# A change to a kernel

A Trainium2 kernel in raw Bass. Each change is traced through the code before it is run; then its result is given, and at the end why.

## The inputs

From the reference program:

~~~python
kernel_name = 'mk_sandwich_d1_jaxref_r2_a587f1'
~~~

The reference program's inputs, by name, type and shape:

~~~text
L0_attn_x: float32 [2, 8192, 512]
L0_attn_W_alpha_w: float32 [512, 512]
L0_attn_W_alpha_b: float32 [512]
L0_attn_W_B_w: float32 [512, 512]
L0_attn_W_B_b: float32 [512]
L0_attn_W_C_w: float32 [512, 512]
L0_attn_W_C_b: float32 [512]
L0_attn_D_param: float32 [512]
L0_attn_ln_w: float32 [512]
L0_attn_ln_b: float32 [512]
L0_ffn_weight: float32 [512, 512]
~~~

## The kernel

This version passes the check below. Parts that the changes do not touch are left out, as marked.

~~~python
from contextlib import ExitStack
import numpy as np
import concourse.bass as bass
from concourse import mybir
ALU = mybir.AluOpType
ACT = mybir.ActivationFunctionType
F32 = mybir.dt.float32
F16 = mybir.dt.float16
AX_X = mybir.AxisListType.X
RMAX = bass.bass_isa.ReduceOp.max
P = 128
EPS = 1e-5
ROUND = 1.5 * 2.0 ** 23
TINY = 1e-30
W_TOP = 2.0 ** 14
N_SCALE = 2.0 ** 11
Z_SCALE = 2.0 ** 10
H_TOP = 2.0 ** 15
LAG_N = 1
LAG_T1 = 2
LAG_D = 4
LAG_AU = 5
LAG_SPLIT = 6
LAG_Y = 9
LAG_Z = 10
LAG_Q = 11
LAG_F = 12
ROUND_BEATS = 16
def gated_scan_ternary_block(nc, x, Wa, ba, WB, bB, WC, bC, D, lw, lb, FW, ident, signs, out):
    B, T, DM = x.shape
    C = DM // P
    G = 4
    TILES = B * T // P
    GT = G * P
    assert B == 2 and C == 4 and DM == 512 and T % (2 * GT) == 0 and C == G
    assert TILES % ROUND_BEATS == 0
    SQ = float(np.sqrt(DM))
    HAD = float(np.float32(1.0 / np.sqrt(DM)))
    XS, DXS, OS, SS = ROUND_BEATS, 8, 4, 16
    with ExitStack() as ctx:
        def sb(name, shape, dt=F32):
            return ctx.enter_context(nc.sbuf_tensor(name, shape, dt))
        def bank(name):
            return ctx.enter_context(nc.psum_tensor(name, [P, DM], F32))
        def sem(name):
            return ctx.enter_context(nc.semaphore(name))
        WaT = sb("WaT", [P, 2, C, DM], F16)
        WBT = sb("WBT", [P, 2, C, DM], F16)
        WCT = sb("WCT", [P, 2, C, DM], F16)
# ... lines 50 to 52 left out
        I128 = sb("I128", [P, P])
        I16 = sb("I16", [P, P], F16)
        ones = sb("ones", [P, P])
        Dbc = sb("Dbc", [P, DM])
# ... lines 57 to 99 left out
        Wa_raw, WB_raw = hf[:, 0, :, :], hf[:, 1, :, :]
        Wa_l, WB_l = xt[:, XS - 2 * C:XS - C, :], xt[:, XS - C:XS, :]
        WC_raw = sb("WC_raw", [P, C, DM])
        FW_raw = sb("FW_raw", [P, C, DM])
        WC_s = WB_l
        lwb = ob[:, 0, :]
        lbb = ob[:, 1, :]
        junk = ob[:, 3, :]
        cols = sb("cols", [P, 24, C])
# ... lines 109 to 112 left out
        TA, TB, AL, UU, YY, XH, FF, TS = [bank(n) for n in ("TA", "TB", "AL", "UU", "YY", "XH", "FF", "TS")]
        turns = (TS, FF)
        TQ = TS[:, 0:DM // 2].bitcast(F16)
        x_loaded = [sem(f"x_loaded{n}") for n in range(XS)]
        stored = [sem(f"stored{n}") for n in range(OS)]
        wa_loaded = [sem(f"wa_loaded{j}") for j in range(C)]
        wb_loaded = [sem(f"wb_loaded{j}") for j in range(C)]
        (row_loaded, d_loaded, wc_loaded, fw_loaded, memset_done,
         prep_v, wl_done, w_scaled, w_turned, w_hi, w_lo, squares_done, norms_done, top_done, wc_hi,
         bnx_done, aggx_done, tx_done, powx_done, nbx_done, r1_done, er_done, gr_done, n1_done,
         T1_done, hi1_done, lo1_done, AL_done, U_done, sig_done, uev_done, scan_done,
         hhi_done, hlo_done, dx_done, db_done, Y_done, yev_done, bny_done, aggy_done, ty_done, powfy_done,
         x1_done, bnz_done, cy_done, aggz_done, tz_done, powz_done, nbz_done, z_done,
         bf1_done, bf2_done, T2_done, hi2_done, lo2_done, XH_done, amax_done, step_done,
         recip_done, q_done, q16_done, T3_done, qT_done, F_done, fev_done, bnf_done, aggf_done, tf_done,
         nbf_done, fin_done, final_done) = [sem(n) for n in (
            "row_loaded", "d_loaded", "wc_loaded", "fw_loaded", "memset_done",
            "prep_v", "wl_done", "w_scaled", "w_turned", "w_hi", "w_lo", "squares_done", "norms_done", "top_done", "wc_hi",
            "bnx_done", "aggx_done", "tx_done", "powx_done", "nbx_done", "r1_done", "er_done", "gr_done", "n1_done",
            "T1_done", "hi1_done", "lo1_done", "AL_done", "U_done", "sig_done", "uev_done", "scan_done",
# ... lines 133 to 136 left out
            "nbf_done", "fin_done", "final_done")]
        def wait(eng, s, count):
            if not isinstance(count, int) or count > 0:
                eng.wait_ge(s, count)
        def live(k0, tile):
            return not isinstance(k0, int) or 0 <= k0 + tile < TILES
        def beats(eng, beat, before, last=LAG_F + 1):
            for s in range(ROUND_BEATS):
                if s in before:
                    before[s]()
                beat(0, s)
            with eng.Fori(ROUND_BEATS, TILES - ROUND_BEATS + 1, ROUND_BEATS) as k0:
                for s in range(ROUND_BEATS):
                    beat(k0, s)
            for s in range(last):
                beat(TILES, s)
        def rows(k0, n):
            half = n // (2 * G)
            return (n // G) % 2, k0 * (P // 2) + half * GT + (n % G) * P
        block = ctx.enter_context(nc.Block())
        ready = {}
        @block.vector
        def _(dve):
            count = [0]
            def step(ins):
                count[0] += 1
                ins.then_inc(prep_v, 1)
                dve.wait_ge(prep_v, count[0])
            def rows_of(first, loaded, W_raw, W_l, badd, b_in, b_out, rm, wi, sa, name):
                for j in range(C):
                    dve.wait_ge(loaded[j], 16)
                    step(nc.vector.scalar_tensor_tensor(out=junk, in0=W_raw[:, j, :], scalar=1.0, in1=lbb,
                                                        op0=ALU.mult, op1=ALU.mult, accum_out=badd[:, j:j + 1]))
                    dve.wait_ge(wl_done, first + j + 1)
                    nc.vector.tensor_reduce(rm[:, j:j + 1], W_l[:, j, :], AX_X, ALU.max, apply_absolute_value=True)
                step(nc.vector.tensor_tensor(b_out, badd, b_in, ALU.add))
                step(nc.vector.tensor_scalar(rm, rm, TINY, None, ALU.max))
                step(nc.vector.reciprocal(wi, rm))
                step(nc.vector.tensor_scalar(wi, wi, W_TOP, None, ALU.mult))
                ready[name] = count[0]
                step(nc.vector.tensor_scalar(sa, rm, 1.0 / W_TOP, 1.0 / N_SCALE, ALU.mult, ALU.mult))
            def low_parts(first, WT):
                for j in range(C):
                    dve.wait_ge(w_hi, first + j + 1)
                    nc.vector.tensor_tensor(WT[:, 1, :, j * P:(j + 1) * P],
                                            turns[j % 2][:, :].rearrange("p (c n) -> p c n", c=C),
                                            WT[:, 0, :, j * P:(j + 1) * P], ALU.subtract).then_inc(w_lo, 1)
            def state_scales():
                dve.wait_ge(wc_loaded, 2 * 16)
                step(nc.vector.tensor_scalar(ab, bBp, -1.0, None, ALU.mult))
                step(nc.vector.tensor_tensor(ab, ab, bBp, ALU.max))
                dve.wait_ge(norms_done, 1)
                step(nc.vector.tensor_tensor(nrm, nrm, rmB, ALU.mult))
                step(nc.vector.scalar_tensor_tensor(out=sig, in0=nrm, scalar=SQ * 1.001, in1=ab,
                                                    op0=ALU.mult, op1=ALU.add))
                step(nc.vector.tensor_scalar(sig, sig, T / H_TOP, TINY, ALU.mult, ALU.max))
                ready["sig"] = count[0]
                step(nc.vector.reciprocal(isig, sig))
                step(nc.vector.tensor_tensor(su, saB, isig, ALU.mult))
                step(nc.vector.tensor_tensor(bu, bBp, isig, ALU.mult))
                ready["su"] = count[0]
            def wc_scale():
                dve.wait_ge(w_hi, 3 * C)
                step(nc.vector.tensor_reduce(top, WC_s.rearrange("p c d -> p (c d)"), AX_X, ALU.max,
                                             apply_absolute_value=True))
                ready["top"] = count[0]
                dve.wait_ge(top_done, 1)
                step(nc.vector.tensor_scalar(gtop, gtop, TINY, None, ALU.max))
                step(nc.vector.reciprocal(ginv, gtop))
                step(nc.vector.tensor_scalar(ginv, ginv, W_TOP, None, ALU.mult))
                step(nc.vector.tensor_scalar(Gp, gtop, 1.0 / W_TOP, None, ALU.mult))
                ready["ginv"] = count[0]
            def wc_low():
                dve.wait_ge(wc_hi, 1)
                step(nc.vector.scalar_tensor_tensor(out=WCT[:, 1, :, :].rearrange("p c d -> p (c d)"),
                                                    in0=WC_s.rearrange("p c d -> p (c d)"), scalar=ginv,
                                                    in1=WCT[:, 0, :, :].rearrange("p c d -> p (c d)"),
                                                    op0=ALU.mult, op1=ALU.subtract))
                ready["WC"] = count[0]
            def tern_scales():
                dve.wait_ge(fw_loaded, 2 * 16)
                step(nc.vector.tensor_reduce(asum, FW_raw[:, :, :], AX_X, ALU.add, apply_absolute_value=True))
                step(nc.vector.tensor_scalar(sc, asum, 1.0 / DM, 1e-5, ALU.mult, ALU.max))
                step(nc.vector.tensor_scalar(hp, sc, 0.5, None, ALU.mult))
                step(nc.vector.tensor_scalar(hn, sc, -0.5, None, ALU.mult))
                step(nc.vector.tensor_scalar(swc, sc, HAD / Z_SCALE, None, ALU.mult))
            def tern(j):
                step(nc.vector.tensor_scalar(junk, FW_raw[:, j, :], hn[:, j:j + 1], None, ALU.is_lt))
                step(nc.vector.scalar_tensor_tensor(out=FW_raw[:, j, :], in0=FW_raw[:, j, :], scalar=hp[:, j:j + 1],
                                                    in1=junk, op0=ALU.is_gt, op1=ALU.subtract))
                ready["tern", j] = count[0]
            def diagonal():
                for j in range(C):
                    step(nc.vector.tensor_scalar(swbc[:, j * P:(j + 1) * P], I128[:, :], swc[:, j:j + 1],
                                                 None, ALU.mult))
                ready["diag"] = count[0]
            def tern_first():
                tern_scales()
                tern(0)
                tern(1)
            def tern_rest():
                tern(2)
                tern(3)
                diagonal()
            dve.wait_ge(row_loaded, 5 * 16)
            rows_of(0, wa_loaded, Wa_raw, Wa_l, baw, ba_c, bap, rmA, wiA, saA, "A")
            rows_of(C, wb_loaded, WB_raw, WB_l, bBw, bB_c, bBp, rmB, wiB, saB, "B")
            before = {2: lambda: low_parts(0, WaT), 3: lambda: low_parts(C, WBT), 4: state_scales,
                      6: wc_scale, 8: wc_low, 9: tern_first, 10: tern_rest}
            def beat(k0, s):
                y, z, p, f, a = s - LAG_Y, s - LAG_Z, s - LAG_Q, s - LAG_F, s - LAG_SPLIT
                m, d = s - LAG_N, s - LAG_D
                sx, sm, sy, sz, sp_, sf = s % SS, m % SS, y % SS, z % SS, p % SS, f % SS
                sfy = s % SS
                if live(k0, a):
                    par, j = (a // G) % 2, a % G
                    wait(dve, uev_done, k0 + a + 1)
                    wait(dve, sig_done, k0 + a + 1)
# ... lines 255 to 261 left out
                    nc.vector.tensor_tensor_scan(hf[:, par, j, :], al[:, a % 2, :], UU[:, :], start,
                                                 ALU.mult, ALU.add).then_inc(scan_done, 1)
                if live(k0, z):
                    wait(dve, powz_done, k0 + z + 1)
# ... lines 266 to 293 left out
                if live(k0, m):
                    wait(dve, aggx_done, k0 + m + 1)
                    nc.vector.tensor_scalar(ve_x[:, sm, 0:1], mv_x[:, sm, 1:2], 1.0 + EPS, EPS * EPS,
                                            ALU.mult, ALU.add)
                    nc.vector.tensor_scalar(ve_x[:, sm, 1:2], mv_x[:, sm, 1:2], EPS, None,
                                            ALU.add).then_inc(tx_done, 1)
                if live(k0, f):
                    wait(dve, fev_done, k0 + f + 1)
                    nc.vector.bn_stats(st_f[:, sf, :], fb[:, f % 2, :]).then_inc(bnf_done, 1)
                if live(k0, f):
                    wait(dve, bnf_done, k0 + f + 1)
                if live(k0, y):
# ... lines 306 to 309 left out
                    nc.vector.scalar_tensor_tensor(out=yb[:, y % 2, :], in0=YY[:, :], scalar=gr[:, sy, :],
                                                   in1=dx[:, y % DXS, :], op0=ALU.mult,
                                                   op1=ALU.add).then_inc(yev_done, 1)
                if live(k0, f):
                    nc.vector.bn_aggr(mv_f[:, sf, :], st_f[:, sf, :]).then_inc(aggf_done, 1)
# ... lines 315 to 336 left out
                if live(k0, y):
                    wait(dve, aggy_done, k0 + y + 1)
                    nc.vector.tensor_tensor(ve_fy[:, sfy, 1:2], mv_y[:, sy, 1:2], er[:, sy, :],
                                            ALU.add).then_inc(ty_done, 1)
                if live(k0, d):
                    wait(dve, dx_done, k0 + d + 1)
                    wait(dve, r1_done, k0 + d + 1)
                    nc.vector.scalar_tensor_tensor(out=dx[:, d % DXS, :], in0=bCb[:, :], scalar=r1[:, d % SS, :],
                                                   in1=dx[:, d % DXS, :], op0=ALU.mult,
                                                   op1=ALU.add).then_inc(db_done, 1)
                if live(k0, f):
                    wait(dve, powfy_done, k0 + y + 1)
                    nc.vector.scalar_tensor_tensor(out=nb_f[:, sf, :], in0=mv_f[:, sf, 0:1], scalar=rs_fy[:, sfy, 0:1],
                                                   in1=cy[:, sf, :], op0=ALU.mult, op1=ALU.subtract,
                                                   reverse1=True).then_inc(nbf_done, 1)
                if live(k0, s):
                    wait(dve, x_loaded[s % XS], k0 + 16)
                    nc.vector.bn_stats(st_x[:, sx, :], xt[:, s % XS, :]).then_inc(bnx_done, 1)
                if live(k0, z):
                    wait(dve, hi2_done, k0 + z + 1)
# ... lines 357 to 359 left out
                if live(k0, y):
                    wait(dve, powfy_done, k0 + y + 1)
                    nc.vector.scalar_tensor_tensor(out=xt[:, y % XS, :], in0=yb[:, y % 2, :], scalar=rs_fy[:, sfy, 1:2],
                                                   in1=xt[:, y % XS, :], op0=ALU.mult,
                                                   op1=ALU.add).then_inc(x1_done, 1)
                    wait(dve, x1_done, k0 + y + 1)
                    nc.vector.bn_stats(st_z[:, sy, :], xt[:, y % XS, :]).then_inc(bnz_done, 1)
                if live(k0, s):
                    wait(dve, bnx_done, k0 + s + 1)
# ... lines 369 to 375 left out
                if live(k0, y):
                    wait(dve, aggz_done, k0 + y + 1)
                    nc.vector.tensor_scalar(ve_z[:, sy, :], mv_z[:, sy, 1:2], EPS, None, ALU.add).then_inc(tz_done, 1)
            beats(dve, beat, before)
        @block.tensor
        def _(pe):
            def turn(n):
                j = n % C
                if n < 2 * C:
                    pe.wait_ge(w_scaled, n + 1)
                elif n < 3 * C:
                    pe.wait_ge(wc_loaded, 2 * 16)
                else:
                    pe.wait_ge(prep_v, ready["tern", j])
                if n >= 2:
                    pe.wait_ge(w_lo if n - 2 < 2 * C else w_hi, n - 1)
                for c in range(C):
                    if n < 2 * C:
                        src = (Wa_l, WB_l)[n // C][:, j, c * P:(c + 1) * P]
                    elif n < 3 * C:
                        src = WC_raw[:, c, j * P:(j + 1) * P]
                    else:
                        src = FW_raw[:, j, c * P:(c + 1) * P]
                    last = nc.tensor.transpose(turns[n % 2][:, c * P:(c + 1) * P], src, I128[:, :])
                last.then_inc(w_turned, 1)
            def row_turn():
                pe.wait_ge(prep_v, ready["diag"])
                pe.wait_ge(w_hi, 4 * C - 1)
                for j in range(C):
                    last = nc.tensor.matmul(TS[:, j * P:(j + 1) * P], ones[:, :], swbc[:, j * P:(j + 1) * P],
                                            start=True, stop=True)
                last.then_inc(w_turned, 1)
            def turns_of(a, b):
                for n in range(a, b):
                    turn(n)
            def last_turns():
                turns_of(3 * C + 2, 4 * C)
                row_turn()
            pe.wait_ge(row_loaded, 5 * 16)
            pe.wait_ge(memset_done, 4)
            turns_of(0, C)
            before = {3: lambda: turns_of(C, 2 * C), 4: lambda: turns_of(2 * C, 2 * C + 2),
                      5: lambda: turns_of(2 * C + 2, 3 * C), 9: lambda: pe.wait_ge(prep_v, ready["WC"]),
                      10: lambda: turns_of(3 * C, 3 * C + 2), 11: last_turns}
            def project(bk, WT, a, i_par, done):
                for p, (wh, nh) in enumerate(((0, 0), (1, 0), (0, 1))):
                    for c in range(C):
                        last = nc.tensor.matmul(bk[:, :], WT[:, wh, c, (a % G) * P:(a % G + 1) * P],
                                                nT[:, i_par, nh, c, :], start=p == 0 and c == 0,
                                                stop=p == 2 and c == C - 1)
                last.then_inc(done, 1)
            def beat(k0, s):
                n = s - LAG_T1
                if live(k0, n):
                    wait(pe, n1_done, k0 + n + 1)
                    wait(pe, lo1_done, k0 + n)
                    for c in range(C):
                        last = nc.tensor.transpose(TA[:, c * P:(c + 1) * P], n1[:, n % 2, c * P:(c + 1) * P], I128[:, :])
                    last.then_inc(T1_done, 1)
                n = s - LAG_F
                if live(k0, n):
                    wait(pe, qT_done, k0 + n + 1)
                    wait(pe, fev_done, k0 + n)
                    for c in range(C):
                        last = nc.tensor.matmul(FF[:, :], qT[:, n % 2, c * P:(c + 1) * P], ternT[:, c, :],
                                                start=c == 0, stop=c == C - 1)
                    last.then_inc(F_done, 1)
                n = s - LAG_Y
                if live(k0, n):
                    par, i = (n // G) % 2, n % G
                    wait(pe, yev_done, k0 + n)
                    for c in range(C):
                        if i == 0:
                            wait(pe, hlo_done, k0 + n + c + 1)
                        for hh, wh in ((0, 0), (0, 1), (1, 0)):
                            last = nc.tensor.matmul(YY[:, :], hT[:, par, hh, c, i * P:(i + 1) * P], WCT[:, wh, c, :],
                                                    start=c == 0 and hh == wh == 0, stop=c == C - 1 and hh == 1)
                    last.then_inc(Y_done, 1)
                a = s - LAG_AU
                if live(k0, a):
                    if a % G == 0:
                        wait(pe, lo1_done, k0 + a + G)
                    wait(pe, sig_done, k0 + a)
                    project(AL, WaT, a, (a // G) % 2, AL_done)
                n = s - LAG_Q
                if live(k0, n):
                    if isinstance(k0, int) and k0 + n == 0:
                        pe.wait_ge(w_hi, 4 * C + 2)
                    wait(pe, q16_done, k0 + n + 1)
                    wait(pe, qT_done, k0 + n)
                    for c in range(C):
                        last = nc.tensor.transpose(TQ[:, c * P:(c + 1) * P], q16[:, n % 2, c * P:(c + 1) * P], I16[:, :])
                    last.then_inc(T3_done, 1)
                n = s - LAG_Z
                if live(k0, n):
                    wait(pe, bf2_done, k0 + n + 1)
                    wait(pe, lo2_done, k0 + n)
                    for c in range(C):
                        last = nc.tensor.transpose(TB[:, c * P:(c + 1) * P], w2[:, n % 2, c * P:(c + 1) * P], I128[:, :])
                    last.then_inc(T2_done, 1)
                if live(k0, a):
                    wait(pe, scan_done, k0 + a)
                    project(UU, WBT, a, (a // G) % 2, U_done)
                if live(k0, n):
                    wait(pe, lo2_done, k0 + n + 1)
                    wait(pe, q_done, k0 + n)
                    for c in range(C):
                        for hl in range(2):
                            last = nc.tensor.matmul(XH[:, c * P:(c + 1) * P], zT[:, n % 2, hl, c * P:(c + 1) * P],
                                                    S128[:, :], start=hl == 0, stop=hl == 1)
                    last.then_inc(XH_done, 1)
            beats(pe, beat, before)
        @block.scalar
        def _(act):
            def scale_rows(name, W_l, wi):
                act.wait_ge(prep_v, ready[name])
                for j in range(C):
                    nc.scalar.activation(W_l[:, j, :], W_l[:, j, :], ACT.Copy,
                                         scale=wi[:, j:j + 1]).then_inc(w_scaled, 1)
            def squares():
                act.wait_ge(w_scaled, 2 * C)
                for j in range(C):
                    if j:
                        act.wait_ge(squares_done, j)
                    nc.scalar.activation(YY[:, :], WB_l[:, j, :], ACT.Square, scale=1.0 / W_TOP,
                                         accum_out=ssq[:, j:j + 1]).then_inc(squares_done, 1)
            def high_parts(first, WT):
                for j in range(C):
                    act.wait_ge(w_turned, first + j + 1)
                    nc.scalar.activation(WT[:, 0, :, j * P:(j + 1) * P],
                                         turns[j % 2][:, :].rearrange("p (c n) -> p c n", c=C),
                                         ACT.Copy).then_inc(w_hi, 1)
            def state_scaled(a, b):
                act.wait_ge(prep_v, ready["sig"])
                for j in range(a, b):
                    act.wait_ge(w_turned, 2 * C + j + 1)
                    nc.scalar.activation(WC_s[:, j, :], turns[j % 2][:, :], ACT.Copy,
                                         scale=sig[:, j:j + 1]).then_inc(w_hi, 1)
            def wc_high():
                act.wait_ge(prep_v, ready["ginv"])
                nc.scalar.activation(WCT[:, 0, :, :].rearrange("p c d -> p (c d)"),
                                     WC_s.rearrange("p c d -> p (c d)"), ACT.Copy, scale=ginv).then_inc(wc_hi, 1)
            def tern_out(a, b):
                for j in range(a, b):
                    act.wait_ge(w_turned, 3 * C + j + 1)
                    nc.scalar.activation(ternT[:, :, j * P:(j + 1) * P],
                                         turns[j % 2][:, :].rearrange("p (c n) -> p c n", c=C),
                                         ACT.Copy).then_inc(w_hi, 1)
            def last_out():
                tern_out(2, C)
                act.wait_ge(w_turned, 4 * C + 1)
                nc.scalar.activation(swbc[:, :], TS[:, :], ACT.Copy).then_inc(w_hi, 1)
                nc.scalar.activation(I16[:, :], I128[:, :], ACT.Copy).then_inc(w_hi, 1)
            def third():
                high_parts(C, WBT)
                squares()
            act.preload_act_table(ACT.Sigmoid)
            scale_rows("A", Wa_l, wiA)
            high_parts(0, WaT)
            scale_rows("B", WB_l, wiB)
            before = {3: third, 4: lambda: state_scaled(0, 2), 5: lambda: state_scaled(2, C),
                      6: lambda: act.wait_ge(prep_v, ready["su"]), 7: wc_high,
                      10: lambda: tern_out(0, 2), 11: last_out}
            def beat(k0, s):
                a = s - LAG_SPLIT
                if live(k0, a):
                    j = a % G
                    wait(act, U_done, k0 + a + 1)
                    nc.scalar.activation(UU[:, :], UU[:, :], ACT.Identity, bias=bu[:, j:j + 1],
                                         scale=su[:, j:j + 1]).then_inc(uev_done, 1)
                n = s - LAG_T1
                if live(k0, n):
# ... lines 548 to 550 left out
                        wait(act, U_done, k0 + n - G)
                    nc.scalar.activation(nT[:, par, 0, :, i * P:(i + 1) * P], TA[:, :].rearrange("p (c t) -> p c t", c=C),
                                         ACT.Copy, scale=N_SCALE).then_inc(hi1_done, 1)
                if live(k0, a):
                    par, j = (a // G) % 2, a % G
                    wait(act, scan_done, k0 + a + 1)
                    if j == 0:
# ... lines 558 to 609 left out
                    wait(act, dx_done, k0 + n - 1)
                    nc.scalar.activation(n1[:, n % 2, :], xt[:, n % XS, :], ACT.Identity, bias=nb_x[:, q, :],
                                         scale=rs_x[:, q, 0:1]).then_inc(n1_done, 1)
            beats(act, beat, before)
        @block.gpsimd
        def _(pool):
            pool.memset(pw[:, 0:1], -0.5).then_inc(memset_done, 1)
            pool.memset(pw[:, 1:2], 0.5).then_inc(memset_done, 1)
            pool.memset(ones[:, :], 1.0).then_inc(memset_done, 1)
            pool.memset(ve_fy[:, :, :], 1.0).then_inc(memset_done, 1)
            pool.wait_ge(memset_done, 4)
            pool.wait_ge(row_loaded, 5 * 16)
            for first, loaded, W_raw, W_l in ((0, wa_loaded, Wa_raw, Wa_l), (C, wb_loaded, WB_raw, WB_l)):
                for j in range(C):
                    pool.wait_ge(loaded[j], 16)
                    nc.gpsimd.tensor_tensor(W_l[:, j, :], W_raw[:, j, :], lwb, ALU.mult).then_inc(wl_done, 1)
            def norms():
                pool.wait_ge(squares_done, C)
                nc.gpsimd.tensor_tensor(nrm, ssq, pw[:, 1:2].broadcast_to([P, C]), ALU.pow).then_inc(norms_done, 1)
            def common_top():
                pool.wait_ge(prep_v, ready["top"])
                pool.partition_all_reduce(gtop, top, P, RMAX).then_inc(top_done, 1)
            before = {2: lambda: pool.wait_ge(d_loaded, 16), 4: norms, 6: common_top, 12: lambda: pool.wait_ge(w_hi, 4 * C + 2)}
            def halves(ap, stage):
                if stage == 1:
                    return ap[:, 0:DM // 2], ap[:, DM // 2:DM]
                v = ap.rearrange("p (g h b) -> p g h b", g=2, h=2)
                return v[:, :, 0, :], v[:, :, 1, :]
            def beat(k0, s):
                y, z, f, a = s - LAG_Y, s - LAG_Z, s - LAG_F, s - LAG_SPLIT
                if live(k0, a):
                    par, j = (a // G) % 2, a % G
                    wait(pool, hhi_done, k0 + a + 1)
                    nc.gpsimd.tensor_tensor(hT[:, par, 1, j, :], hf[:, par, j, :], hT[:, par, 0, j, :],
                                            ALU.subtract).then_inc(hlo_done, 1)
                if live(k0, z):
                    wait(pool, z_done, k0 + z + 1)
                    wait(pool, bf2_done, k0 + z)
                    (a0, a1), (o0, o1) = halves(zb[:, z % 2, :], 1), halves(w1[:, :], 1)
                    nc.gpsimd.tensor_tensor(o0, a0, a1, ALU.add)
                    nc.gpsimd.tensor_tensor(o1, a0, a1, ALU.subtract).then_inc(bf1_done, 1)
                n = s - LAG_N
                if live(k0, n):
                    q = n % SS
                    wait(pool, tx_done, k0 + n + 1)
                    nc.gpsimd.tensor_tensor(rs_x[:, q, :], ve_x[:, q, :], pw[:, 0:2], ALU.pow).then_inc(powx_done, 1)
                if live(k0, z):
                    wait(pool, bf1_done, k0 + z + 1)
                    wait(pool, T2_done, k0 + z - 1)
                    (a0, a1), (o0, o1) = halves(w1[:, :], 2), halves(w2[:, z % 2, :], 2)
                    nc.gpsimd.tensor_tensor(o0, a0, a1, ALU.add)
                    nc.gpsimd.tensor_tensor(o1, a0, a1, ALU.subtract).then_inc(bf2_done, 1)
                if live(k0, y) or live(k0, f):
                    if live(k0, f):
                        wait(pool, tf_done, k0 + f + 1)
                    if live(k0, y):
                        wait(pool, ty_done, k0 + y + 1)
                    nc.gpsimd.tensor_tensor(rs_fy[:, s % SS, :], ve_fy[:, s % SS, :], pw[:, 0:1].broadcast_to([P, 2]),
                                            ALU.pow).then_inc(powfy_done, 1)
                n = s - LAG_T1
                if live(k0, n):
                    wait(pool, n1_done, k0 + n + 1)
                    wait(pool, yev_done, k0 + n - DXS + 1)
                    nc.gpsimd.tensor_tensor(dx[:, n % DXS, :], n1[:, n % 2, :], Dbc[:, :], ALU.mult).then_inc(dx_done, 1)
                if live(k0, f):
                    wait(pool, fin_done, k0 + f + 1)
                    nc.gpsimd.tensor_tensor(ob[:, f % OS, :], ob[:, f % OS, :], xt[:, f % XS, :],
                                            ALU.add).then_inc(final_done, 1)
                if live(k0, y):
                    q = y % SS
                    wait(pool, tz_done, k0 + y + 1)
                    nc.gpsimd.tensor_tensor(rs_z[:, q, :], ve_z[:, q, :], pw[:, 0:1], ALU.pow).then_inc(powz_done, 1)
            beats(pool, beat, before)
        @block.sync
        def _(sp):
            def load(k0, n):
                b, t0 = rows(k0, n)
                wait(sp, final_done, k0 + n - XS + 1)
                sp.dma_start(xt[:, n % XS, :], x[b, bass.ds(t0, P), :]).then_inc(x_loaded[n % XS], 16)
            def row(v):
                return v.rearrange("(a d) -> a d", a=1).broadcast_to([P, DM])
            sp.dma_start(lwb, row(lw)).then_inc(row_loaded, 16)
            sp.dma_start(lbb, row(lb)).then_inc(row_loaded, 16)
            for j in range(C):
                sp.dma_start(Wa_raw[:, j, :], Wa[j * P:(j + 1) * P, :]).then_inc(wa_loaded[j], 16)
            sp.dma_start(ba_c, ba.rearrange("(j p) -> p j", p=P), allow_slow_non_contiguous=True).then_inc(row_loaded, 16)
            sp.dma_start(bB_c, bB.rearrange("(j p) -> p j", p=P), allow_slow_non_contiguous=True).then_inc(row_loaded, 16)
            sp.dma_start(I128[:, :], ident[:, :]).then_inc(row_loaded, 16)
            for j in range(C):
                sp.dma_start(WB_raw[:, j, :], WB[j * P:(j + 1) * P, :]).then_inc(wb_loaded[j], 16)
            sp.dma_start(Dbc[:, :], row(D)).then_inc(d_loaded, 16)
            for n in range(C):
                load(0, n)
            sp.dma_start(WC_raw[:, :, :], WC.rearrange("(j p) d -> p j d", p=P)).then_inc(wc_loaded, 16)
            sp.dma_start(bCb[:, :], row(bC)).then_inc(wc_loaded, 16)
            for n in range(C, 2 * C):
                load(0, n)
            sp.dma_start(FW_raw[:, :, :], FW.rearrange("(j p) d -> p j d", p=P)).then_inc(fw_loaded, 16)
            sp.dma_start(S128[:, :], signs[:, :]).then_inc(fw_loaded, 16)
            def beat(k0, s):
                n = s - XS
                if live(k0, n):
                    b, t0 = rows(k0, n)
                    wait(sp, final_done, k0 + n + 1)
                    sp.dma_start(out[b, bass.ds(t0, P), :], ob[:, n % OS, :]).then_inc(stored[n % OS], 16)
                if live(k0, s) and not (isinstance(k0, int) and k0 + s < 2 * C):
                    if isinstance(k0, int) and k0 + s == XS - 2 * C:
                        sp.wait_ge(w_turned, C)
                    if isinstance(k0, int) and k0 + s == XS - C:
                        sp.wait_ge(prep_v, ready["WC"])
                    load(k0, s)
            beats(sp, beat, {}, XS)
            for n in range(OS):
                sp.wait_ge(stored[n], 16 * TILES // OS)
_INS = ["L0_attn_x", "L0_attn_W_alpha_w", "L0_attn_W_alpha_b", "L0_attn_W_B_w", "L0_attn_W_B_b", "L0_attn_W_C_w",
        "L0_attn_W_C_b", "L0_attn_D_param", "L0_attn_ln_w", "L0_attn_ln_b", "L0_ffn_weight"]
def kernel(**inputs):
# ... lines 727 to 735 left out
    for name, a in given:
        arrays[f"in_{name}_dram"] = a
        args.append(nc.dram_tensor(f"in_{name}_dram", a.shape, mybir.dt.from_np(a.dtype), kind="ExternalInput").ap())
    x = given[0][1]
    args.append(nc.dram_tensor("out_0_dram", x.shape, mybir.dt.float32, kind="ExternalOutput").ap())
# ... lines 741 to 744 left out
~~~

## The check

Each version is built for the chip and then run in the instruction-level simulator with its race detector on. The run must end, and the outputs must be finite and agree with the reference within bounds. A version can fail by a data race, a semaphore race, a deadlock, NaN or inf, wrong values, a read of memory that it has not written, or a refusal by the build. The simulator fills memory that was never written with NaN and refuses most reads of bytes that still belong to an earlier tile.

## Change 1, to the kernel above

~~~diff
--- before.py
+++ after.py
@@ -117,7 +117,7 @@
         stored = [sem(f"stored{n}") for n in range(OS)]
         wa_loaded = [sem(f"wa_loaded{j}") for j in range(C)]
         wb_loaded = [sem(f"wb_loaded{j}") for j in range(C)]
-        (row_loaded, d_loaded, wc_loaded, fw_loaded, memset_done,
+        (lw_loaded, ident_loaded, row_loaded, d_loaded, wc_loaded, fw_loaded, memset_done,
          prep_v, wl_done, w_scaled, w_turned, w_hi, w_lo, squares_done, norms_done, top_done, wc_hi,
          bnx_done, aggx_done, tx_done, powx_done, nbx_done, r1_done, er_done, gr_done, n1_done,
          T1_done, hi1_done, lo1_done, AL_done, U_done, sig_done, uev_done, scan_done,
@@ -126,7 +126,7 @@
          bf1_done, bf2_done, T2_done, hi2_done, lo2_done, XH_done, amax_done, step_done,
          recip_done, q_done, q16_done, T3_done, qT_done, F_done, fev_done, bnf_done, aggf_done, tf_done,
          nbf_done, fin_done, final_done) = [sem(n) for n in (
-            "row_loaded", "d_loaded", "wc_loaded", "fw_loaded", "memset_done",
+            "lw_loaded", "ident_loaded", "row_loaded", "d_loaded", "wc_loaded", "fw_loaded", "memset_done",
             "prep_v", "wl_done", "w_scaled", "w_turned", "w_hi", "w_lo", "squares_done", "norms_done", "top_done", "wc_hi",
             "bnx_done", "aggx_done", "tx_done", "powx_done", "nbx_done", "r1_done", "er_done", "gr_done", "n1_done",
             "T1_done", "hi1_done", "lo1_done", "AL_done", "U_done", "sig_done", "uev_done", "scan_done",
@@ -140,10 +140,12 @@
                 eng.wait_ge(s, count)
         def live(k0, tile):
             return not isinstance(k0, int) or 0 <= k0 + tile < TILES
-        def beats(eng, beat, before, last=LAG_F + 1):
+        def steps_at(steps, k0, s):
+            if isinstance(k0, int) and k0 == 0 and s in steps:
+                for part in steps[s]:
+                    part()
+        def beats(eng, beat, last=LAG_F + 1):
             for s in range(ROUND_BEATS):
-                if s in before:
-                    before[s]()
                 beat(0, s)
             with eng.Fori(ROUND_BEATS, TILES - ROUND_BEATS + 1, ROUND_BEATS) as k0:
                 for s in range(ROUND_BEATS):
@@ -162,19 +164,28 @@
                 count[0] += 1
                 ins.then_inc(prep_v, 1)
                 dve.wait_ge(prep_v, count[0])
-            def rows_of(first, loaded, W_raw, W_l, badd, b_in, b_out, rm, wi, sa, name):
-                for j in range(C):
-                    dve.wait_ge(loaded[j], 16)
-                    step(nc.vector.scalar_tensor_tensor(out=junk, in0=W_raw[:, j, :], scalar=1.0, in1=lbb,
-                                                        op0=ALU.mult, op1=ALU.mult, accum_out=badd[:, j:j + 1]))
-                    dve.wait_ge(wl_done, first + j + 1)
-                    nc.vector.tensor_reduce(rm[:, j:j + 1], W_l[:, j, :], AX_X, ALU.max, apply_absolute_value=True)
-                step(nc.vector.tensor_tensor(b_out, badd, b_in, ALU.add))
+            def top_of_rows(first, loaded, W_raw, W_l, rm, blocks):
+                for j in blocks:
+                    if j % 2:
+                        dve.wait_ge(loaded[j], 16)
+                        step(nc.vector.tensor_tensor(W_l[:, j, :], W_raw[:, j, :], lwb, ALU.mult))
+                    else:
+                        dve.wait_ge(wl_done, (first + j) // 2 + 1)
+                    step(nc.vector.tensor_reduce(rm[:, j:j + 1], W_l[:, j, :], AX_X, ALU.max,
+                                                 apply_absolute_value=True))
+            def row_scales(rm, wi, sa, name):
                 step(nc.vector.tensor_scalar(rm, rm, TINY, None, ALU.max))
                 step(nc.vector.reciprocal(wi, rm))
                 step(nc.vector.tensor_scalar(wi, wi, W_TOP, None, ALU.mult))
                 ready[name] = count[0]
                 step(nc.vector.tensor_scalar(sa, rm, 1.0 / W_TOP, 1.0 / N_SCALE, ALU.mult, ALU.mult))
+            def whole_bias(W_raw, badd, b_in, b_out, name):
+                dve.wait_ge(row_loaded, 3 * 16)
+                for j in range(C):
+                    step(nc.vector.scalar_tensor_tensor(out=junk, in0=W_raw[:, j, :], scalar=1.0, in1=lbb,
+                                                        op0=ALU.mult, op1=ALU.mult, accum_out=badd[:, j:j + 1]))
+                step(nc.vector.tensor_tensor(b_out, badd, b_in, ALU.add))
+                ready[name] = count[0]
             def low_parts(first, WT):
                 for j in range(C):
                     dve.wait_ge(w_hi, first + j + 1)
@@ -182,7 +193,6 @@
                                             turns[j % 2][:, :].rearrange("p (c n) -> p c n", c=C),
                                             WT[:, 0, :, j * P:(j + 1) * P], ALU.subtract).then_inc(w_lo, 1)
             def state_scales():
-                dve.wait_ge(wc_loaded, 2 * 16)
                 step(nc.vector.tensor_scalar(ab, bBp, -1.0, None, ALU.mult))
                 step(nc.vector.tensor_tensor(ab, ab, bBp, ALU.max))
                 dve.wait_ge(norms_done, 1)
@@ -230,24 +240,28 @@
                     step(nc.vector.tensor_scalar(swbc[:, j * P:(j + 1) * P], I128[:, :], swc[:, j:j + 1],
                                                  None, ALU.mult))
                 ready["diag"] = count[0]
-            def tern_first():
-                tern_scales()
-                tern(0)
-                tern(1)
-            def tern_rest():
-                tern(2)
-                tern(3)
-                diagonal()
-            dve.wait_ge(row_loaded, 5 * 16)
-            rows_of(0, wa_loaded, Wa_raw, Wa_l, baw, ba_c, bap, rmA, wiA, saA, "A")
-            rows_of(C, wb_loaded, WB_raw, WB_l, bBw, bB_c, bBp, rmB, wiB, saB, "B")
-            before = {2: lambda: low_parts(0, WaT), 3: lambda: low_parts(C, WBT), 4: state_scales,
-                      6: wc_scale, 8: wc_low, 9: tern_first, 10: tern_rest}
+            def top_A(*blocks):
+                top_of_rows(0, wa_loaded, Wa_raw, Wa_l, rmA, blocks)
+            def top_B(*blocks):
+                top_of_rows(C, wb_loaded, WB_raw, WB_l, rmB, blocks)
+            front = {2: [lambda: dve.wait_ge(lw_loaded, 16), lambda: top_A(1, 0, 3, 2), lambda: row_scales(rmA, wiA, saA, "A")],
+                     3: [lambda: top_B(1, 0)],
+                     4: [lambda: top_B(3, 2), lambda: row_scales(rmB, wiB, saB, "B")],
+                     6: [state_scales]}
+            during = {2: [lambda: whole_bias(Wa_raw, baw, ba_c, bap, "ba")],
+                      3: [lambda: low_parts(0, WaT)],
+                      4: [lambda: whole_bias(WB_raw, bBw, bB_c, bBp, "bB")],
+                      5: [lambda: low_parts(C, WBT)],
+                      6: [tern_scales, lambda: tern(0)],
+                      7: [wc_scale], 8: [wc_low],
+                      9: [lambda: tern(1), diagonal],
+                      10: [lambda: tern(2), lambda: tern(3)]}
             def beat(k0, s):
                 y, z, p, f, a = s - LAG_Y, s - LAG_Z, s - LAG_Q, s - LAG_F, s - LAG_SPLIT
                 m, d = s - LAG_N, s - LAG_D
                 sx, sm, sy, sz, sp_, sf = s % SS, m % SS, y % SS, z % SS, p % SS, f % SS
                 sfy = s % SS
+                steps_at(front, k0, s)
                 if live(k0, a):
                     par, j = (a // G) % 2, a % G
                     wait(dve, uev_done, k0 + a + 1)
@@ -297,6 +311,7 @@
                                             ALU.mult, ALU.add)
                     nc.vector.tensor_scalar(ve_x[:, sm, 1:2], mv_x[:, sm, 1:2], EPS, None,
                                             ALU.add).then_inc(tx_done, 1)
+                steps_at(during, k0, s)
                 if live(k0, f):
                     wait(dve, fev_done, k0 + f + 1)
                     nc.vector.bn_stats(st_f[:, sf, :], fb[:, f % 2, :]).then_inc(bnf_done, 1)
@@ -339,6 +354,8 @@
                     nc.vector.tensor_tensor(ve_fy[:, sfy, 1:2], mv_y[:, sy, 1:2], er[:, sy, :],
                                             ALU.add).then_inc(ty_done, 1)
                 if live(k0, d):
+                    if isinstance(k0, int) and k0 + d == 0:
+                        dve.wait_ge(wc_loaded, 2 * 16)
                     wait(dve, dx_done, k0 + d + 1)
                     wait(dve, r1_done, k0 + d + 1)
                     nc.vector.scalar_tensor_tensor(out=dx[:, d % DXS, :], in0=bCb[:, :], scalar=r1[:, d % SS, :],
@@ -376,7 +393,7 @@
                 if live(k0, y):
                     wait(dve, aggz_done, k0 + y + 1)
                     nc.vector.tensor_scalar(ve_z[:, sy, :], mv_z[:, sy, 1:2], EPS, None, ALU.add).then_inc(tz_done, 1)
-            beats(dve, beat, before)
+            beats(dve, beat)
         @block.tensor
         def _(pe):
             def turn(n):
@@ -411,12 +428,12 @@
             def last_turns():
                 turns_of(3 * C + 2, 4 * C)
                 row_turn()
-            pe.wait_ge(row_loaded, 5 * 16)
+            pe.wait_ge(ident_loaded, 16)
             pe.wait_ge(memset_done, 4)
-            turns_of(0, C)
-            before = {3: lambda: turns_of(C, 2 * C), 4: lambda: turns_of(2 * C, 2 * C + 2),
-                      5: lambda: turns_of(2 * C + 2, 3 * C), 9: lambda: pe.wait_ge(prep_v, ready["WC"]),
-                      10: lambda: turns_of(3 * C, 3 * C + 2), 11: last_turns}
+            after_T1 = {3: [lambda: turns_of(0, C)], 4: [lambda: turns_of(C, C + 2)], 5: [lambda: turns_of(C + 2, 2 * C)],
+                        6: [lambda: turns_of(2 * C, 2 * C + 2)], 7: [lambda: turns_of(2 * C + 2, 3 * C)],
+                        9: [lambda: pe.wait_ge(prep_v, ready["WC"])],
+                        10: [lambda: turns_of(3 * C, 3 * C + 2)], 11: [last_turns]}
             def project(bk, WT, a, i_par, done):
                 for p, (wh, nh) in enumerate(((0, 0), (1, 0), (0, 1))):
                     for c in range(C):
@@ -432,6 +449,7 @@
                     for c in range(C):
                         last = nc.tensor.transpose(TA[:, c * P:(c + 1) * P], n1[:, n % 2, c * P:(c + 1) * P], I128[:, :])
                     last.then_inc(T1_done, 1)
+                steps_at(after_T1, k0, s)
                 n = s - LAG_F
                 if live(k0, n):
                     wait(pe, qT_done, k0 + n + 1)
@@ -484,7 +502,7 @@
                             last = nc.tensor.matmul(XH[:, c * P:(c + 1) * P], zT[:, n % 2, hl, c * P:(c + 1) * P],
                                                     S128[:, :], start=hl == 0, stop=hl == 1)
                     last.then_inc(XH_done, 1)
-            beats(pe, beat, before)
+            beats(pe, beat)
         @block.scalar
         def _(act):
             def scale_rows(name, W_l, wi):
@@ -526,17 +544,15 @@
                 act.wait_ge(w_turned, 4 * C + 1)
                 nc.scalar.activation(swbc[:, :], TS[:, :], ACT.Copy).then_inc(w_hi, 1)
                 nc.scalar.activation(I16[:, :], I128[:, :], ACT.Copy).then_inc(w_hi, 1)
-            def third():
-                high_parts(C, WBT)
-                squares()
             act.preload_act_table(ACT.Sigmoid)
-            scale_rows("A", Wa_l, wiA)
-            high_parts(0, WaT)
-            scale_rows("B", WB_l, wiB)
-            before = {3: third, 4: lambda: state_scaled(0, 2), 5: lambda: state_scaled(2, C),
-                      6: lambda: act.wait_ge(prep_v, ready["su"]), 7: wc_high,
-                      10: lambda: tern_out(0, 2), 11: last_out}
+            after_hi1 = {2: [lambda: scale_rows("A", Wa_l, wiA)], 3: [lambda: high_parts(0, WaT)],
+                         4: [lambda: scale_rows("B", WB_l, wiB)],
+                         5: [lambda: high_parts(C, WBT), squares, lambda: act.wait_ge(prep_v, ready["ba"])],
+                         6: [lambda: state_scaled(0, 2)], 7: [lambda: state_scaled(2, C)], 8: [wc_high],
+                         10: [lambda: tern_out(0, 2)], 11: [last_out]}
+            front = {6: [lambda: act.wait_ge(prep_v, ready["su"])]}
             def beat(k0, s):
+                steps_at(front, k0, s)
                 a = s - LAG_SPLIT
                 if live(k0, a):
                     j = a % G
@@ -551,6 +567,7 @@
                         wait(act, U_done, k0 + n - G)
                     nc.scalar.activation(nT[:, par, 0, :, i * P:(i + 1) * P], TA[:, :].rearrange("p (c t) -> p c t", c=C),
                                          ACT.Copy, scale=N_SCALE).then_inc(hi1_done, 1)
+                steps_at(after_hi1, k0, s)
                 if live(k0, a):
                     par, j = (a // G) % 2, a % G
                     wait(act, scan_done, k0 + a + 1)
@@ -610,7 +627,7 @@
                     wait(act, dx_done, k0 + n - 1)
                     nc.scalar.activation(n1[:, n % 2, :], xt[:, n % XS, :], ACT.Identity, bias=nb_x[:, q, :],
                                          scale=rs_x[:, q, 0:1]).then_inc(n1_done, 1)
-            beats(act, beat, before)
+            beats(act, beat)
         @block.gpsimd
         def _(pool):
             pool.memset(pw[:, 0:1], -0.5).then_inc(memset_done, 1)
@@ -618,9 +635,8 @@
             pool.memset(ones[:, :], 1.0).then_inc(memset_done, 1)
             pool.memset(ve_fy[:, :, :], 1.0).then_inc(memset_done, 1)
             pool.wait_ge(memset_done, 4)
-            pool.wait_ge(row_loaded, 5 * 16)
-            for first, loaded, W_raw, W_l in ((0, wa_loaded, Wa_raw, Wa_l), (C, wb_loaded, WB_raw, WB_l)):
-                for j in range(C):
+            def products(loaded, W_raw, W_l):
+                for j in range(0, C, 2):
                     pool.wait_ge(loaded[j], 16)
                     nc.gpsimd.tensor_tensor(W_l[:, j, :], W_raw[:, j, :], lwb, ALU.mult).then_inc(wl_done, 1)
             def norms():
@@ -629,7 +645,9 @@
             def common_top():
                 pool.wait_ge(prep_v, ready["top"])
                 pool.partition_all_reduce(gtop, top, P, RMAX).then_inc(top_done, 1)
-            before = {2: lambda: pool.wait_ge(d_loaded, 16), 4: norms, 6: common_top, 12: lambda: pool.wait_ge(w_hi, 4 * C + 2)}
+            front = {2: [lambda: pool.wait_ge(lw_loaded, 16), lambda: products(wa_loaded, Wa_raw, Wa_l), lambda: pool.wait_ge(d_loaded, 16)],
+                     3: [lambda: products(wb_loaded, WB_raw, WB_l)],
+                     6: [norms], 8: [common_top], 12: [lambda: pool.wait_ge(w_hi, 4 * C + 2)]}
             def halves(ap, stage):
                 if stage == 1:
                     return ap[:, 0:DM // 2], ap[:, DM // 2:DM]
@@ -637,6 +655,7 @@
                 return v[:, :, 0, :], v[:, :, 1, :]
             def beat(k0, s):
                 y, z, f, a = s - LAG_Y, s - LAG_Z, s - LAG_F, s - LAG_SPLIT
+                steps_at(front, k0, s)
                 if live(k0, a):
                     par, j = (a // G) % 2, a % G
                     wait(pool, hhi_done, k0 + a + 1)
@@ -679,7 +698,7 @@
                     q = y % SS
                     wait(pool, tz_done, k0 + y + 1)
                     nc.gpsimd.tensor_tensor(rs_z[:, q, :], ve_z[:, q, :], pw[:, 0:1], ALU.pow).then_inc(powz_done, 1)
-            beats(pool, beat, before)
+            beats(pool, beat)
         @block.sync
         def _(sp):
             def load(k0, n):
@@ -688,23 +707,28 @@
                 sp.dma_start(xt[:, n % XS, :], x[b, bass.ds(t0, P), :]).then_inc(x_loaded[n % XS], 16)
             def row(v):
                 return v.rearrange("(a d) -> a d", a=1).broadcast_to([P, DM])
-            sp.dma_start(lwb, row(lw)).then_inc(row_loaded, 16)
+            load(0, 0)
+            sp.dma_start(lwb, row(lw)).then_inc(lw_loaded, 16)
+            for j in range(2):
+                sp.dma_start(Wa_raw[:, j, :], Wa[j * P:(j + 1) * P, :]).then_inc(wa_loaded[j], 16)
+            sp.dma_start(I128[:, :], ident[:, :]).then_inc(ident_loaded, 16)
+            load(0, 1)
+            for j in range(2, C):
+                sp.dma_start(Wa_raw[:, j, :], Wa[j * P:(j + 1) * P, :]).then_inc(wa_loaded[j], 16)
+            sp.dma_start(Dbc[:, :], row(D)).then_inc(d_loaded, 16)
             sp.dma_start(lbb, row(lb)).then_inc(row_loaded, 16)
-            for j in range(C):
-                sp.dma_start(Wa_raw[:, j, :], Wa[j * P:(j + 1) * P, :]).then_inc(wa_loaded[j], 16)
             sp.dma_start(ba_c, ba.rearrange("(j p) -> p j", p=P), allow_slow_non_contiguous=True).then_inc(row_loaded, 16)
             sp.dma_start(bB_c, bB.rearrange("(j p) -> p j", p=P), allow_slow_non_contiguous=True).then_inc(row_loaded, 16)
-            sp.dma_start(I128[:, :], ident[:, :]).then_inc(row_loaded, 16)
+            load(0, 2)
             for j in range(C):
                 sp.dma_start(WB_raw[:, j, :], WB[j * P:(j + 1) * P, :]).then_inc(wb_loaded[j], 16)
-            sp.dma_start(Dbc[:, :], row(D)).then_inc(d_loaded, 16)
-            for n in range(C):
+            for n in range(3, C + 2):
                 load(0, n)
             sp.dma_start(WC_raw[:, :, :], WC.rearrange("(j p) d -> p j d", p=P)).then_inc(wc_loaded, 16)
             sp.dma_start(bCb[:, :], row(bC)).then_inc(wc_loaded, 16)
-            for n in range(C, 2 * C):
+            sp.dma_start(FW_raw[:, :, :], FW.rearrange("(j p) d -> p j d", p=P)).then_inc(fw_loaded, 16)
+            for n in range(C + 2, 2 * C):
                 load(0, n)
-            sp.dma_start(FW_raw[:, :, :], FW.rearrange("(j p) d -> p j d", p=P)).then_inc(fw_loaded, 16)
             sp.dma_start(S128[:, :], signs[:, :]).then_inc(fw_loaded, 16)
             def beat(k0, s):
                 n = s - XS
@@ -718,7 +742,7 @@
                     if isinstance(k0, int) and k0 + s == XS - C:
                         sp.wait_ge(prep_v, ready["WC"])
                     load(k0, s)
-            beats(sp, beat, {}, XS)
+            beats(sp, beat, XS)
             for n in range(OS):
                 sp.wait_ge(stored[n], 16 * TILES // OS)
 _INS = ["L0_attn_x", "L0_attn_W_alpha_w", "L0_attn_W_alpha_b", "L0_attn_W_B_w", "L0_attn_W_B_b", "L0_attn_W_C_w",
~~~

### Trace

1. Hunks in order.
 - New semaphores `lw_loaded` and `ident_loaded`, added in both tuples at the same position.
 - `beats` loses `before`; `steps_at` runs listed parts only when `k0` is the integer 0.
 - DVE: `rows_of` becomes `top_of_rows`, `row_scales`, `whole_bias`; odd `W_l` products move to DVE; `state_scales` loses its `wc_loaded` wait; the preparation spreads over beats 2 to 10; the first `db` step gains that wait.
 - PE: waits `ident_loaded`; turns 0 to 11 move to beats 3 to 7.
 - ACT: scaling, high parts and squares move to beats 2 to 8.
 - Pool: even products at beats 2 and 3, `norms` at 6, `common_top` at 8.
 - SP: load order changes; `row_loaded` keeps three DMAs.

2. Do steps run twice, or under a dynamic index? `isinstance(k0, int) and k0 == 0` is false for the `Fori` index and for `TILES`, so each part is emitted once. Could a `ready` key be read before it exists? The vector body is written before the others, and its beats fill "A", "ba", "B", "bB", "sig", "su", "top", "ginv", "WC", "tern", "diag". The keys the other engines ask for are among these.

3. Load counts. `row_loaded` receives `lbb`, `ba_c`, `bB_c`: 48, matching `3 * 16`. `wc_loaded` and `fw_loaded` still reach 32. `load` covers 0, 1, 2, then 3 to 5, then 6 and 7: eight tiles, once each. None waits, because `n - XS + 1` is not positive, so SP is free until beat 8.

4. `wl_done`. Pool increments for j = 0, 2 of A, then j = 0, 2 of B: 1, 2, 3, 4. DVE waits `(first + j) // 2 + 1`: A gives 1 and 2, B gives 3 and 4. Odd blocks wait `loaded[j]` on DVE, and `lw_loaded` was waited at the start of beat 2. Pool waits `lw_loaded` itself. Who orders `whole_bias` reading even `W_raw` blocks? Pool waited `loaded[j]` before the product whose `wl_done` DVE consumed, so the load precedes it.

5. Is every DVE read after write covered? Odd products, reductions and scales all go through `step`, which waits `prep_v`. The Trainium skill's Vector page warns that a DRAIN does not make a same-engine read safe; those semaphore waits do. The new `tensor_tensor` has SBUF operands of matching shape, all spanning 128 partitions.

6. `I128` without the old DVE wait: `diagonal` reads it at beat 9. By then DVE has waited `w_hi` 12, behind ACT's `w_turned` waits, behind PE's `ident_loaded`. ACT's `I16` copy sits behind `w_turned` too. Covered.

7. Beats 2 and 3 by hand. DVE beat 2 front needs only loads and Pool's beat-2 products. ACT `scale_rows("A")` waits `ready["A"]`, then gives `w_scaled` 1 to 4. PE beat 3 does T1 of tile 1, then turns 0 to 3; turn 2 needs `w_lo` 1, turn 3 needs 2. ACT `high_parts(0)` at beat 3 follows `hi1`, which needs the T1 just before the turns. DVE `low_parts(0)` at beat 3 follows those. Its `tx_done` for tile 2 comes before `during`, so Pool is not held. No cycle.

8. Beats 4 and 5. Turns 4 and 5 need `w_scaled` 5 and 6 and `w_lo` 3 and 4, from beat 3. Turns 6 and 7 need `w_lo` 5 and 6, from DVE's beat-5 `low_parts`, fed by ACT's beat-5 `high_parts` on turns 4 and 5. This alternation advances. TS and FF are rewritten only after both readers of turn n-2, so the PSUM page's bank warning is met.

9. Is WBT ready for `project(UU, ...)` at beat 5, a = 0? That reads block 0. Turn 6, earlier on PE, waited `w_lo` 5, which follows `w_hi` 5. Block 1 at beat 6 has `w_lo` 6 from turn 7. Block 2 at beat 7 has turn 8's `w_lo` 7; block 3 at beat 8 has turn 9's `w_lo` 8. WaT is behind `w_lo` 4. Every block is closed.

10. Beat 6. `norms` waits `squares_done` 4, from ACT beat 5; `state_scales` waits `norms_done`. ACT's front waits "su" before `UU` is scaled. Scan of tile 0 needs `uev_done` 1, which needs `U_done` 1 from beat 5. `bBp` came from beat 4. `bap` is waited by ACT through "ba" at beat 5, ahead of the first `AL` consumer (its lines are left out).

11. Does DVE at beat 7 deadlock with Pool at beat 8? `wc_scale` waits `top_done`, while `common_top` is in Pool's beat-8 front. Pool must first finish beat 7: `hhi_done` 2, `tx_done` 7, `n1_done` 6. `tx_done` for m = 6 is issued before `during`. `hhi` of a = 1 needs `scan_done` 2, at the top of DVE beat 7, and ACT past `state_scaled(2, C)`, which needs turns 10 and 11 (`w_hi` 9 and 10, already from beat 6). `n1` of tile 5 is ACT beat 6. Pool therefore reaches beat 8, and `ready["top"]` is published before DVE waits. It closes.

12. Beats 8 to 11. `wc_high` waits "ginv" from DVE beat 7; `wc_low` waits `wc_hi`, after hi1 of tile 6. PE's "WC" wait at beat 9 precedes the first Y. `tern(0)` and `tern(1)` precede turns 12 and 13; `tern(2)` and `tern(3)` precede 14 and 15. `diagonal` at beat 9 uses `swc` from beat 6. `w_hi` still ends at 18, waited before TQ.

13. Aliases. Wa_raw is `hf[:, 0]`, first overwritten by scan at beat 6; its last reader is beat 2. WB_raw is overwritten at beat 10; its last reader is beat 4. `lwb`, `lbb`, `junk` lie in `ob`, whose first output use is beat 12. xt slots 8 to 11 reload after `w_turned` 4, hence after all A turns; slots 12 to 15 after "WC". `squares` uses YY before beat 9, and PE's turn 10 waits `w_hi` 9, after the squares. `state_scaled` overwrites WB_l after `w_turned` 9 and "sig", hence after all squares.

14. `bCb`: first read is the d = 0 step at beat 4, now preceded by `wc_loaded` 32. `Dbc` keeps Pool's `d_loaded` wait ahead of the first `dx`. S128 is covered for PE by "WC", which follows DVE's `fw_loaded`.

15. Weighing: the riskiest new waits are `top_done` across beats 7 and 8, closed by `tx_done` preceding `during`, and the WBT read at beat 5, closed by turn 6's `w_lo` 5. Left-out beat lines, with the placement of `lo1` and small-buffer aliases, remain unseen. The printed lines show no fault, so a pass is forecast.

Verdict before the run: it passes the check (chance of passing: 85 in 100).

### Result

The version passed the check.

## Why change 1 passed

A near version failed with a data race:

~~~text
RaceCondition: Single-core race (core 0)
READ(cols) without proper synchronization with prior op WRITE(cols) which is DVE instruction #14, but this READ is only synchronized with DVE instructions through #13.
Prior Instruction I-78 : DVE TensorReduce wait:S[prep_v]>=2 out=[dt.float32@cols_set+27:[[96, 128], [1, 1]]] in=[dt.float32@xt_set+5632:[[8192, 128], [1, 512]]] op=AluOpType.max axis=AxisListType.X apply_absolute_value=True 
[cut]
~~~

From that version to this one:

~~~diff
--- before.py
+++ after.py
@@ -172,5 +172,6 @@
                     else:
                         dve.wait_ge(wl_done, (first + j) // 2 + 1)
-                    nc.vector.tensor_reduce(rm[:, j:j + 1], W_l[:, j, :], AX_X, ALU.max, apply_absolute_value=True)
+                    step(nc.vector.tensor_reduce(rm[:, j:j + 1], W_l[:, j, :], AX_X, ALU.max,
+                                                 apply_absolute_value=True))
             def row_scales(rm, wi, sa, name):
                 step(nc.vector.tensor_scalar(rm, rm, TINY, None, ALU.max))
~~~

The easiest place to break was the removal of `rows_of`. There the `tensor_reduce` into `rm[:, j:j + 1]` had no `step`. It was protected by `step(nc.vector.tensor_tensor(b_out, badd, b_in, ALU.add))`, whose increment and wait stood between the last reduce and the first read of `rm`. The change moves that addition into `whole_bias`, after the scales, so `row_scales` follows the reductions directly. In this version `step(nc.vector.tensor_reduce(...))` makes DVE wait for each reduction itself.

The near version differs only there. Its message names I-78, with input `xt_set+5632`. 5632 / 512 is slot 11, block 3 of `Wa_l`, and it waits `prep_v` at 2, the second odd product. The block order is 1, 0, 3, 2, so after block 3's reduce only block 2's unstepped reduce comes before `row_scales`. The cut message does not name the reader; it is likely `tensor_scalar(rm, rm, TINY, None, ALU.max)`.

The message gives the checker's rule: a read of a DVE write needs synchronization through that write, here #14, not #13. The Vector page says likewise that the DRAIN does not make a same-engine read-after-write safe.

The trace in hindsight. The forecast was right. Step 5 decided it: reductions "all go through `step`", which is exactly what the near version lacked. Step 5 did not mention that the old protection, the `b_out` addition, had moved away. The pass settles, for the simulator, the waits across beats 7 and 8 (step 11) and the WBT order (step 9). Steps 10, 11 and 13 leaned in part on left-out beat lines: the `AL` consumer, the `n1` placement and the first use of `ob`. The chip: not run.

To carry over. When a change moves a waited instruction out from between an unwaited VectorE write and its VectorE reader, check that a wait for the write or for a later VectorE compute instruction, or an explicit drain, still stands between the write and the read.
